# A change to a kernel

A Trainium2 kernel in raw Bass. Each change is traced through the code before it is run; then its result is given, and at the end why.

## The inputs

From the reference program:

~~~python
kernel_name = 'mk_conv_attn_hybrid_d2_conv_nchw256_r2_dcbaa4'
~~~

The reference program's inputs, by name, type and shape:

~~~text
x: float32 [4, 128, 32, 32]
L0_conv_Wq: float32 [16, 128]
L0_conv_bq: float32 [16]
L0_conv_Wk: float32 [16, 128]
L0_conv_bk: float32 [16]
L0_conv_Wv: float32 [128, 128]
L0_conv_bv: float32 [128]
L0_conv_gamma: float32 [1]
L1_attn_qkv_w: float32 [128, 2048]
L1_attn_qkv_b: float32 [2048]
L1_attn_lunchbox: float32 [128, 32]
L1_attn_proj_w: float32 [1024, 128]
L1_attn_proj_b: float32 [128]
L1_ffn_router_w: float32 [8, 128]
L1_ffn_w1: float32 [8, 341, 128]
L1_ffn_w2: float32 [8, 128, 341]
L1_ffn_w3: float32 [8, 341, 128]
~~~

## The kernel

This version passes the check below. Parts that the changes do not touch are left out, as marked.

~~~python
from contextlib import ExitStack
import concourse.bass as bass
from concourse import mybir
ALU = mybir.AluOpType
ACT = mybir.ActivationFunctionType
AX_X = mybir.AxisListType.X
F32 = mybir.dt.float32
F32R = mybir.dt.float32r
BF16 = mybir.dt.bfloat16
I32 = mybir.dt.int32
P = 128
C_IDENT = 0
# ... lines 13 to 15 left out
C_TILE = 145
# ... lines 17 to 21 left out
C_COLS = C_HIGH + 16
class Uses:
    def __init__(self, filled, drained, order):
        self.filled, self.drained = filled, drained
        self.at = {use: n for n, use in enumerate(order)}
        assert len(self.at) == len(order)
    def before(self, i, use, n=0):
        return self.at[use, i, n] + 1
    def after(self, i, use, n=0):
        return self.at[use, i, n] + 2
    def full(self, i, use, n=0):
        return self.at[use, i, n] + 1
def conv_attn_moe_kernel(nc, x, cst, tri, tokid, pad_ids, wqk, bqk, wvT, bvB, gammaB, wq, bq, lunch, wvD, bvD, wp, bpB,
                         routerT, w13, w2T, out):
    IMAGES, C, N = x.shape
    TILES = N // P
    TOKENS = IMAGES * N
    DQK = 16
    STACK = 4 * DQK
    HEADS = wp.shape[1]
    EXPERTS = routerT.shape[1]
    HID2 = w13.shape[2]
    HID = HID2 // 2
    CHUNK = -(-HID // 3)
    REGION = TOKENS + P
# ... lines 47 to 52 stand in the diff
    HALVES = 2 * IMAGES
    SLOTS8 = 8
    WORDS = [-(-tiles // SLOTS8) for _, tiles in PASSES]
    H13 = 170
    W_A = HID2 // 2 + 1
    HALF = N // 2
    VCOLS = C + 1
# ... lines 60 to 66 stand in the diff
    with ExitStack() as ctx:
        def sb(name, shape, dt=F32):
            return ctx.enter_context(nc.sbuf_tensor(name + "_sb", shape, dt))
        def psum(name, shape):
            return ctx.enter_context(nc.psum_tensor(name, shape, F32))
        def sem(name):
            return ctx.enter_context(nc.semaphore(name))
        cst_s = sb("cst_s", [P, C_COLS])
# ... lines 75 to 90 left out
        values = sb("values", [P, 2 * RING * N])
# ... lines 92 to 103 left out
        xt = sb("xt", [P, TILES, C])
# ... lines 105 to 108 left out
        probs = sb("probs", [P, TILES, N])
        rden = sb("rden", [P, TILES])
        t1 = sb("t1", [P, TILES, C])
# ... lines 112 to 116 left out
        ln1 = sb("ln1", [P, TILES, C])
# ... lines 118 to 133 left out
        t2 = sb("t2", [P, IMAGES * TILES, C])
# ... lines 135 to 143 left out
        regions = sb("regions", [P, EXPERTS + 1])
# ... lines 145 to 150 left out
        second = sb("second", [P, TILES])
        pick = sb("pick", [P, 2, TILES, EXPERTS])
        both = sb("both", [P, TILES, EXPERTS], BF16)
        place8 = sb("place8", [P, 1])
        base = sb("base", [P, EXPERTS])
        tok = sb("tok", [P, 2 * TILES], I32)
# ... lines 157 to 166 stand in the diff
        x_hi, x_lo = ([part[:, b * P:(b + 1) * P] for b in range(2)] for part in (lnT_hi, lnT_lo))
        w2_s = [wq_s[0:CHUNK, :].rearrange("p (e c) -> p e c", c=C), wvD_s[0:CHUNK], xc[0:CHUNK, :].rearrange("p (e c) -> p e c", c=C)]
        spare, used = probs[:].rearrange("p m n -> p (m n)"), [0]
        def place(cols):
            used[0] += cols
            assert used[0] <= TILES * N
            return spare[:, used[0] - cols:used[0]]
        w13_hi = place(W13).bitcast(F32R)
        x_rows = [place(XW) for _ in range(SLOTS8)]
        y_rows = [place(C) for _ in range(SLOTS8)]
        spent = v_ext[:].rearrange("p n c -> p (n c)")
# ... lines 178 to 185 stand in the diff
        loaded = {n: sem(f"{n}_loaded") for n in ("cst", "wqk", "bqk", "turn", "wv", "attn", "router", "w2", "tok")}
        x_loaded, w13_loaded, w13_parts = sem("x_loaded"), sem("w13_loaded"), sem("w13_parts")
        consts_made, pool_made = sem("consts_made"), sem("pool_made")
        K = TILES // 2
        def order_a(h):
            def next_image(i):
                return [("qk", i, 0), ("v", i, 0)] + [("scores", i, n) for n in range(TILES)] + [("rows", i, 0)]
            first = [("qk", 0, 0), ("xt", 0, 0), ("wv", 0, 0)] + [("bp", 0, 0)] * (h == 0) + [("rows", 0, 0)]
            order, last = first, IMAGES - 1
            for i in range(IMAGES):
                if i > 0:
                    order += [("turned", i - 1, 1)] * (h == 1) + [("ln2", i - 1, h)] + [("route", i - 1, 0)] * (h == 0)
                if i < last:
                    order += next_image(i + 1)
                    order += [("turned", i, 0)] * (h == 0) + [("xt", i + 1, 0)]
            if h == 0:
                order += [("turned", last, 0), ("turned", last, 1), ("ln2", last, 0), ("ln2", last, 1), ("route", last, 0), ("rank", last, 0)]
# ... lines 203 to 213 left out
        A = [Uses(sem(f"a_filled{h}"), sem(f"a_drained{h}"), order_a(h)) for h in range(2)]
        S = [Uses(sem(f"s_filled{b}"), sem(f"s_drained{b}"), order_s(b)) for b in range(2)]
# ... lines 216 to 224 left out
        xs_stored = [sem(f"xs_stored{i}") for i in range(IMAGES)]
# ... lines 226 to 229 left out
        setup, den_ready, tok_step = sem("setup"), sem("den_ready"), sem("tok_step")
# ... lines 231 to 236 left out
        gathered = [sem(f"gathered{k}") for k in range(SLOTS8)]
        scattered = [sem(f"scattered{k}") for k in range(SLOTS8)]
# ... lines 239 to 242 left out
        y_loaded = [[sem(f"y_loaded{h}_{k}") for k in range(2)] for h in range(HALVES)]
        y_added, y_turned = sem("y_added"), sem("y_turned")
        out_kept, out_stored = sem("out_kept"), sem("out_stored")
        def at_least(eng, s, value):
            if not isinstance(value, int) or value > 0:
                eng.wait_ge(s, value)
# ... lines 249 to 251 left out
        ident = cst_s[:, C_IDENT:C_IDENT + P]
        block = ctx.enter_context(nc.Block())
        @block.sync
        def _(sp):
            sp.dma_start(xc[:], x[0]).then_inc(x_loaded, 16)
            sp.dma_start(wqk_s[:], wqk).then_inc(loaded["wqk"], 16)
            sp.dma_start(vec_s[:, 0:1], bqk).then_inc(loaded["bqk"], 16)
            sp.dma_start(cst_s[:], cst).then_inc(loaded["cst"], 16)
            sp.dma_start(wvD_s[:], wvD).then_inc(loaded["turn"], 16)
            sp.dma_start(bpB_s[:], bpB).then_inc(loaded["turn"], 16)
            for dst, src in ((vec_s[:, 1:2], gammaB), (wvT_s[:], wvT), (bvB_s[:], bvB)):
                sp.dma_start(dst, src).then_inc(loaded["wv"], 16)
            for dst, src in ((wq_s[:], wq), (bq_s[:], bq), (lunch_s[:], lunch), (bvD_s[:], bvD), (wp_raw, wp)):
                sp.dma_start(dst, src).then_inc(loaded["attn"], 16)
            sp.dma_start(tri_s[:], tri).then_inc(loaded["router"], 16)
            sp.dma_start(routerT_s[:], routerT).then_inc(loaded["router"], 16)
            sp.dma_start(tok[:], tokid).then_inc(loaded["tok"], 16)
            def load_x(i):
                if i == 1:
                    sp.wait_ge(Cb[1].filled, Cb[1].full(0, "v"))
                else:
                    sp.wait_ge(A[1].filled, A[1].full(i - 1, "xt"))
                sp.dma_start(xc[:], x[bass.ds(i, 1)].rearrange("i c n -> c (i n)")).then_inc(x_loaded, 16)
            load_x(1)
            sp.wait_ge(pads_made, 1)
            sp.dma_start(xs_dram[SURPLUS:SURPLUS + EXPERTS * P, :].rearrange("(e p) c -> p e c", p=P), pads[:]).then_inc(surplus_stored, 16)
            sp.dma_start(w13_raw, w13.rearrange("p e h -> p (e h)")).then_inc(w13_loaded, 16)
            for i in range(2, IMAGES):
                load_x(i)
            last = IMAGES - 1
            sp.wait_ge(A[1].filled, A[1].full(last, "xt"))
            sp.dma_start(w2_s[2], w2T[:, 2]).then_inc(loaded["w2"], 16)
            sp.wait_ge(wv_high, 3)
            sp.dma_start(w2_s[1], w2T[:, 1]).then_inc(loaded["w2"], 16)
            sp.wait_ge(Cb[0].filled, Cb[0].full(last, "qsum"))
            sp.dma_start(w2_s[0], w2T[:, 0]).then_inc(loaded["w2"], 16)
            def load_rows(t, row):
                k = t % SLOTS8
                if t >= SLOTS8:
                    sp.wait_ge(scattered[k], scattered_value(t - SLOTS8, k))
                sp.dma_start(x_rows[k], xs_dram[bass.ds(row, P), :]).then_inc(gathered[k], 16)
            def place_pad(e):
                if e == 0:
                    sp.wait_ge(pads_placed, 1)
# ... lines 296 to 301 stand in the diff
                sp.wait_ge(tables_ready, turn + 1)
                if turn == 0:
                    sp.wait_ge(surplus_stored, 16)
                for i in (range(last - 1), (last - 1,), (last,))[turn]:
                    sp.wait_ge(xs_stored[i], 2 * TILES * 16)
                if turn == 2:
                    sp.wait_ge(pads_stored, EXPERTS * 16)
                for j in range(0, tiles, 4):
                    some = min(4, tiles - j)
                    rows = nc.values_load_multi_w_load_instructions(tables[turn][1][0:1, j:j + some], engines=[mybir.EngineType.SP],
                                                                    min_val=0, max_val=SURPLUS + (EXPERTS - 1) * P)[1]
                    for n in range(some):
# ... lines 314 to 328 stand in the diff
            def mm(bank, lhsT, rhs, start=True, stop=True):
                return nc.tensor.matmul(bank, lhsT, rhs, start=start, stop=stop)
            def project_qk(i):
                pe.wait_ge(x_loaded, i * 16 + 16)
                for h in range(2):
                    pe.wait_ge(A[h].drained, A[h].before(i, "qk"))
                    mm(bank_a[h][:, :], wqk_s[:], xc[:, h * HALF:(h + 1) * HALF]).then_inc(A[h].filled, 1)
            def project_xt(i):
                for h in range(2):
                    pe.wait_ge(A[h].drained, A[h].before(i, "xt"))
                    for j in range(4):
                        n = 4 * h + j
                        last = nc.tensor.transpose(bank_a[h][:, j * C:(j + 1) * C], xc[:, n * P:(n + 1) * P], ident)
# ... lines 342 to 348 left out
            def scores_by_query(i, n):
                if n == 0:
                    pe.wait_ge(stack_step, i * STACK_STEPS + (STACK_STEPS + 1))
                for h in range(2):
                    pe.wait_ge(A[h].drained, A[h].before(i, "scores", n))
                    mm(bank_a[h][:, :], q_stack[0:STACK, n * P:(n + 1) * P],
                       k_stack[0:STACK, h * HALF:(h + 1) * HALF]).then_inc(A[h].filled, 1)
            def max_rows(i):
                pe.wait_ge(max_step, i * MAX_STEPS + MAX_STEPS)
                for h in range(2):
                    pe.wait_ge(A[h].drained, A[h].before(i, "rows"))
# ... lines 360 to 362 left out
            def scores_by_key(i, m):
                if m == 0:
                    for h in range(2):
                        pe.wait_ge(A[h].drained, A[h].after(i, "rows"))
# ... lines 367 to 372 left out
            def weigh_values(i, n):
# ... lines 374 to 377 left out
                for m in range(TILES):
                    if n == (2 if i == 0 else 0):
                        pe.wait_ge(S[m % 2].drained, S[m % 2].after(i, "scores", m // 2))
# ... lines 381 to 387 left out
            def turn_ln1(i, h):
                pe.wait_ge(norm_step, i * NORM_STEPS + LN1_STEP // 2 * (h + 1))
                pe.wait_ge(Cb[h].drained, Cb[h].before(i, "ln1"))
                turn_half(bank_c[h], ln1, h).then_inc(Cb[h].filled, 1)
            def turn_wv():
                pe.wait_ge(loaded["turn"], 32)
# ... lines 394 to 399 left out
                nc.tensor.transpose(bank_a[0][:, 0:P], bpB_s[:], ident).then_inc(A[0].filled, 1)
# ... lines 401 to 426 left out
            def project_heads(i, pair, ks):
# ... lines 428 to 433 left out
                dst = bank_c[h][:, r * 2 * P:(r + 1) * 2 * P]
# ... lines 435 to 440 left out
            def turn_out(i, h):
                uses, bank = routing(i, h)
                pe.wait_ge(Cb[h].drained, Cb[h].after(i, "attn"))
# ... lines 444 to 448 left out
            def turn_ln2(i, h):
                uses, bank = routing(i, h)
                pe.wait_ge(norm_step, i * NORM_STEPS + LN2_STEP[h])
                pe.wait_ge(uses.drained, uses.before(i, "ln2", h))
                turn_half(bank, ln2(i), h).then_inc(uses.filled, 1)
            def route(i, h):
                uses, bank = routing(i, h)
                if h == 0:
                    pe.wait_ge(A[0].drained, A[0].before(i, "route"))
                pe.wait_ge(uses.drained, uses.after(i, "ln2", h))
# ... lines 459 to 462 left out
            def rank(i):
                uses, bank = ranking(i)
                pe.wait_ge(gate_step, i * GATE_STEPS + BOTH_STEP)
                pe.wait_ge(uses.drained, uses.before(i, "rank"))
# ... lines 467 to 474 left out
            def turn_x(t, k):
                if t == 0:
                    pe.wait_ge(A[1].drained, A[1].after(IMAGES - 2, "ln2", 1))
                at_least(pe, x_lo_ready, t)
                pe.wait_ge(gathered[k], gathered_value(t, k))
                nc.tensor.transpose(bank_a[1][:, 0:P], x_rows[k][:, 0:C], ident).then_inc(x_turned, 1)
            def hidden13(t, k, e):
                pe.wait_ge(x_lo_ready, t + 1)
                if t == 0:
                    for s in S:
                        pe.wait_ge(s.drained, s.after(IMAGES - 1, "vh", HEADS // 2 - 1))
                at_least(pe, hidden_ready, t - 1)
                hi, lo = x_hi[k % 2], x_lo[k % 2]
                for h, cols in enumerate((slice(0, W_A), slice(W_A, HID2))):
                    dst = bank_s[k % 2][:, H13 + cols.start:H13 + cols.stop]
# ... lines 490 to 492 left out
            def turn_hidden(t, k):
                pe.wait_ge(hidden_ready, t + 1)
                if t == 0:
                    pe.wait_ge(Cb[0].drained, Cb[0].after(IMAGES - 1, "attn"))
                at_least(pe, hiddenT_ready, t)
                for c in range(3):
                    last = nc.tensor.transpose(bank_c[0][0:CHUNK, c * P:(c + 1) * P], hidden[k % 2][:, c * CHUNK:(c + 1) * CHUNK], ident)
                last.then_inc(hidden_turned, 1)
            def result(t, k, e):
                pe.wait_ge(hiddenT_ready, t + 1)
                if t == 0:
                    pe.wait_ge(Cb[1].drained, Cb[1].after(IMAGES - 1, "attn"))
                at_least(pe, y_kept, t)
                for c in range(3):
                    rows = min(CHUNK, HID - c * CHUNK)
# ... lines 508 to 513 stand in the diff
                bits = (EXPERTS - 1).bit_length()
                if word == 0:
                    pe.wait_ge(tables_ready, turn + 1)
                number = nc.values_load_multi_w_load_instructions(tables[turn][0][0:1, word:word + 1], engines=[mybir.EngineType.PE],
                                                                  min_val=0, max_val=EXPERTS ** SLOTS8 - 1)[1][0]
                for j in range(min(SLOTS8, tiles - word * SLOTS8)):
                    experts[first + word * SLOTS8 + j] = (number >> (bits * j)) & (EXPERTS - 1)
            def tile(t):
                for turn, (first, tiles) in enumerate(PASSES):
                    if first <= t < first + tiles and (t - first) % SLOTS8 == 0:
                        load_experts(turn, (t - first) // SLOTS8)
                hidden13(t, t % SLOTS8, experts[t])
                if t + 2 < FFN_TILES:
                    turn_x(t + 2, (t + 2) % SLOTS8)
                if t >= 1:
                    turn_hidden(t - 1, (t - 1) % SLOTS8)
# ... lines 530 to 601 left out
            def first_scores_by_query(n):
# ... lines 603 to 605 left out
                pe.wait_ge(s.drained, s.before(0, "first", n // 2))
# ... lines 607 to 610 left out
            def weigh_first_values(m):
                pe.wait_ge(S[m % 2].drained, S[m % 2].after(0, "scores", m // 2))
# ... lines 613 to 637 left out
            image(0, first=True)
            for i in range(1, IMAGES - 1):
                image(i)
            image(IMAGES - 1, last=True)
            final = IMAGES - 1
            pe.wait_ge(hidden_cleared, 1)
            pe.wait_ge(loaded["w2"], 48)
            for t in range(1, FFN_TILES):
                tile(t)
                if t == 1:
                    turn_out(final, 1)
                    turn_ln2(final, 0)
                if t == 3:
                    turn_ln2(final, 1)
                if t == 4:
                    for h in range(2):
# ... lines 654 to 669 stand in the diff
                for h in range(2):
                    act.wait_ge(A[h].filled, A[h].full(i, "qk"))
                    act.wait_ge(stack_step, i * STACK_STEPS + 1)
                    nc.scalar.activation(qk_hi[:, h * HALF:(h + 1) * HALF], bank_a[h][:, :], ACT.Identity, bias=vec_s[:, 0:1])
                    nc.scalar.activation(qk_sum[:, h * HALF:(h + 1) * HALF], bank_a[h][:, :], ACT.Identity,
                                         bias=vec_s[:, 0:1]).then_inc(A[h].drained, 1)
            def keep_xt(i):
                for h in range(2):
                    if not isinstance(i, int) or i > 0:
                        act.wait_ge(Cb[h].drained, Cb[h].after(i - 1, "pv", K - 1))
                    act.wait_ge(A[h].filled, A[h].full(i, "xt"))
                    nc.scalar.copy(xt[:, 4 * h:4 * h + 4, :], bank_a[h][:, :].rearrange("p (n c) -> p n c", c=C)).then_inc(A[h].drained, 1)
            def max_rows(i):
                for h in range(2):
                    act.wait_ge(A[h].filled, A[h].full(i, "rows"))
                    nc.scalar.copy(q_stack[STACK:STACK + 2, h * HALF:(h + 1) * HALF],
                                   bank_a[h][STACK:STACK + 2, :]).then_inc(A[h].drained, 1)
            def exps(i, m):
                s = S[m % 2]
                act.wait_ge(s.filled, s.full(i, "scores", m // 2))
                nc.scalar.activation(probs[:, m, :], bank_s[m % 2][:, :], ACT.Exp, scale=DQK ** -0.5).then_inc(s.drained, 1)
            def split_w13(part):
                act.wait_ge(w13_loaded, 16)
                for c in Cb:
                    act.wait_ge(c.filled, c.full(IMAGES - 1, "pv", K - 1))
                nc.scalar.copy(w13_hi[:, part], w13_raw[:, part]).then_inc(w13_parts, 1)
            def keep_wv():
                for h in range(2):
# ... lines 698 to 700 left out
                    nc.scalar.copy(wv_raw[:, part], bank_a[h][:, :]).then_inc(A[h].drained, 1)
                    act.wait_ge(A[h].drained, A[h].after(0, "wv"))
                    act.sem_inc(wv_high, 1)
                act.wait_ge(A[0].filled, A[0].full(0, "bp"))
                nc.scalar.copy(bp_col[:], bank_a[0][:, 0:1]).then_inc(A[0].drained, 1)
                act.wait_ge(A[0].drained, A[0].after(0, "bp"))
# ... lines 707 to 713 left out
            def keep_ln1T(i):
                for h in range(2):
                    act.wait_ge(Cb[h].filled, Cb[h].full(i, "ln1"))
                    nc.scalar.copy(by_stride(lnT_hi, h), bank_c[h][:, :].rearrange("c (p k) -> c p k", k=HEADS)).then_inc(lnT_high, 1)
# ... lines 718 to 729 left out
            def keep_ln2T(i, h):
                uses, bank = routing(i, h)
                act.wait_ge(uses.filled, uses.full(i, "ln2", h))
                nc.scalar.copy(lnT[:, h * HALF:(h + 1) * HALF], bank[:, :]).then_inc(uses.drained, 1)
            def copy_ln2(i, h):
                act.wait_ge(norm_step, i * NORM_STEPS + LN2_STEP[h])
                nc.scalar.copy(ln2x(i)[:, 1, 4 * h:4 * h + 4, 0:C], ln2x(i)[:, 0, 4 * h:4 * h + 4, 0:C]).then_inc(ln2_copied, 1)
            def high_part(t, k):
                act.wait_ge(x_turned, t + 1)
                at_least(act, h13_ready, t - 1)
                nc.scalar.copy(x_hi[k % 2], bank_a[1][:, 0:P]).then_inc(x_hi_ready, 1)
# ... lines 741 to 767 left out
            image(0, first=True)
            for i in range(1, IMAGES - 1):
                image(i)
            image(IMAGES - 1, last=True)
            def silu(t, k):
                act.wait_ge(h13_ready, t + 1)
                at_least(act, hidden_ready, t - 1)
                nc.scalar.activation(silu1[k % 2], bank_s[k % 2][:, H13:H13 + HID], ACT.Silu).then_inc(silu_ready, 1)
            def copy_hiddenT(t, k):
                act.wait_ge(hidden_turned, t + 1)
                at_least(act, y_ready, t - 1)
                nc.scalar.copy(hiddenT[k % 2][0:CHUNK], bank_c[0][0:CHUNK, 0:3 * P].rearrange("p (k n) -> p k n", n=P)).then_inc(hiddenT_ready, 1)
            def keep_y(t, k):
                act.wait_ge(y_ready, t + 1)
# ... lines 782 to 787 stand in the diff
                if t + 2 < FFN_TILES:
                    high_part(t + 2, (t + 2) % SLOTS8)
                if t - 1 in TURNED_BY_ACT:
                    copy_hiddenT(t - 1, (t - 1) % SLOTS8)
                if t >= 2:
                    keep_y(t - 2, (t - 2) % SLOTS8)
            high_part(0, 0)
            high_part(1, 1)
            for t in range(FFN_TILES):
                tile(t)
                if t == 2:
                    keep_ln2T(last, 0)
                if t == 3:
# ... lines 801 to 811 stand in the diff
            def step(ins, s, start, n):
                ins.then_inc(s, 1)
                dve.wait_ge(s, start + n)
            def bcast_e(ap):
                return ap.unsqueeze(2).broadcast_to([P, TILES, EXPERTS])
            def make_stacks(i):
                for h in range(2):
                    dve.wait_ge(A[h].drained, A[h].after(i, "qk"))
                for k, (dst, lo) in enumerate(((q_stack, 0), (k_stack, STACK))):
                    rows = slice(lo, lo + STACK)
                    V.scalar_tensor_tensor(out=dst[0:STACK, :], in0=qk_hi[rows, :].bitcast(F32), scalar=cst_s[rows, C_LOW:C_LOW + 1],
                                           in1=qk_sum[rows, :], op0=ALU.mult, op1=ALU.add).then_inc(stack_step, 1)
            def keep_v(i):
                for h in range(2):
                    dve.wait_ge(A[h].filled, A[h].full(i, "v"))
                    V.scalar_tensor_tensor(out=v_ext[:, 4 * h:4 * h + 4, 0:C], in0=bank_a[h][:, :].rearrange("p (n c) -> p n c", c=C),
                                           scalar=vec_s[:, 1:2], in1=gbv[:].unsqueeze(1).broadcast_to([P, 4, C]),
                                           op0=ALU.mult, op1=ALU.add).then_inc(A[h].drained, 1)
            def row_max(i, n):
                for h in range(2):
                    dve.wait_ge(A[h].filled, A[h].full(i, "scores", n))
                    V.reduce_max(row_max2[:, n, h:h + 1], bank_a[h][:, :], AX_X).then_inc(A[h].drained, 1)
            def negate_max(i):
                s0 = i * MAX_STEPS
                for h in range(2):
                    if i == 0:
                        dve.wait_ge(S[h].drained, S[h].after(0, "first", K - 1))
                    else:
                        dve.wait_ge(A[h].drained, A[h].after(i, "scores", TILES - 1))
# ... lines 841 to 844 left out
                V.tensor_tensor(max_cols[:, :, STACK + 1], neg_max[:], neg_max_hi[:].bitcast(F32), ALU.subtract).then_inc(max_step, 1)
            def attended(i, n):
                c = Cb[n % 2]
                if n % 4 == 0:
                    dve.wait_ge(A[n // 4].drained, A[n // 4].after(i, "xt"))
# ... lines 850 to 853 left out
                V.scalar_tensor_tensor(out=t1[:, n, :], in0=bank_c[n % 2][:, 0:C], scalar=rden[:, n:n + 1],
                                       in1=xt[:, n, :], op0=ALU.mult, op1=ALU.add).then_inc(c.drained, 1)
            def norm_vars(i, tiles, first, eps):
                dve.wait_ge(norm_step, i * NORM_STEPS + (first + 1))
# ... lines 858 to 860 left out
                V.tensor_scalar(var_eps[:, tiles], mean_var[:, tiles, 1], eps, None, ALU.add).then_inc(norm_step, 1)
# ... lines 862 to 866 left out
            def t1_stats(i, n):
                c = Cb[n % 2]
                dve.wait_ge(c.drained, c.after(i, "pv", n // 2))
# ... lines 870 to 872 left out
            def head_weights(i):
                s0 = i * G_STEPS
                dve.wait_ge(Cb[0].filled, Cb[0].full(i, "qsum"))
                V.tensor_reduce(qsum[:], bank_c[0][:, 0:2 * HEADS].rearrange("p (h t) -> p h t", t=2), AX_X, ALU.add).then_inc(Cb[0].drained, 1)
                dve.wait_ge(Cb[0].drained, Cb[0].after(i, "qsum"))
                step(V.tensor_tensor(qsum[:], qsum[:], nbq[:], ALU.add), g_step, s0, 1)
                step(V.tensor_scalar(g_head[:], qsum[:], lunch_sum[:, 0:1], None, ALU.mult), g_step, s0, 2)
                V.tensor_tensor(g_bv[:], g_head[:], bvD_s[:], ALU.mult).then_inc(g_step, 1)
            def low_lnT(i):
                for h in range(2):
                    dve.wait_ge(lnT_high, 2 * i + h + 1)
                    V.tensor_tensor(by_stride(lnT_lo, h), bank_c[h][:, :].rearrange("c (p k) -> c p k", k=HEADS),
                                    by_stride(lnT_hi, h).bitcast(F32), ALU.subtract).then_inc(lnT_low, 1)
# ... lines 886 to 899 left out
            def linear_attended(i, h):
                uses, bank = routing(i, h)
# ... lines 902 to 909 left out
            def norm2(i, h):
                if h == 0:
# ... lines 912 to 914 left out
                    V.tensor_scalar(ln2x(i)[:, :, :, C].bitcast(I32), tok[:].rearrange("p (k n) -> p k n", k=2), float(i * N), None,
                                    ALU.add).then_inc(ids_added, 1)
# ... lines 917 to 926 left out
            def shift_logits(i):
# ... lines 928 to 931 left out
                V.tensor_tensor(logit[:], psl, bcast_e(mx), ALU.subtract).then_inc(A[0].drained, 1)
                dve.wait_ge(A[0].drained, A[0].after(i, "route"))
# ... lines 934 to 959 left out
            def keep_ranks(i):
                uses, bank = ranking(i)
# ... lines 962 to 964 left out
                dve.wait_ge(uses.filled, uses.full(i, "rank"))
                at(V.tensor_tensor(logit[:], bank[:, 0:W].rearrange("p (n e) -> p n e", e=EXPERTS),
                                   base[:].unsqueeze(1).broadcast_to([P, TILES, EXPERTS]), ALU.add))
                V.tensor_tensor(base[:], bank[:, W:W + EXPERTS], base[:], ALU.add).then_inc(uses.drained, 1)
            def set_slots(i):
                at = gate_chain(i, BOTH_STEP + 1)
                at(V.tensor_tensor(pick[:], pick[:], logit[:].unsqueeze(1).broadcast_to([P, 2, TILES, EXPERTS]), ALU.mult))
                slot_f = small[:, 6:8, :].rearrange("p k n -> p (k n)")
                at(V.tensor_reduce(slot_f, pick[:].rearrange("p k n e -> p (k n) e"), AX_X, ALU.add))
                at(V.tensor_copy(slots[:, i, :], slot_f))
            def split_w13(k):
                part = slice(4 * k * HID2, 4 * (k + 1) * HID2)
                dve.wait_ge(w13_parts, k + 1)
                V.tensor_tensor(w13_lo[:, part], w13_raw[:, part], w13_hi[:, part].bitcast(F32), ALU.subtract).then_inc(w13_low, 1)
            marks = [0]
# ... lines 980 to 1030 stand in the diff
            def multiply(t, k):
                dve.wait_ge(silu_ready, t + 1)
                at_least(dve, hidden_turned, t - 1)
                V.tensor_tensor(hidden[k % 2][:, 0:HID], silu1[k % 2], bank_s[k % 2][:, H13 + HID:H13 + HID2], ALU.mult).then_inc(hidden_ready, 1)
            def keep_hiddenT(t, k):
                dve.wait_ge(hidden_turned, t + 1)
                at_least(dve, y_ready, t - 1)
                V.tensor_copy(hiddenT[k % 2][0:CHUNK], bank_c[0][0:CHUNK, 0:3 * P].rearrange("p (k n) -> p k n", n=P)).then_inc(hiddenT_ready, 1)
            def tile(t):
                multiply(t, t % SLOTS8)
                if t + 2 < FFN_TILES:
                    low_part(t + 2, (t + 2) % SLOTS8)
                if t >= 1 and t - 1 not in TURNED_BY_ACT:
                    keep_hiddenT(t - 1, (t - 1) % SLOTS8)
            def place_pads():
                dve.wait_ge(A[0].drained, A[0].after(IMAGES - 1, "rank"))
                V.tensor_copy(pad_rows[:], base[0:1, :]).then_inc(pads_placed, 1)
# ... lines 1048 to 1136 left out
            for bank in (*A, *S, *Cb):
                dve.sem_inc(bank.drained, 1)
            dve.sem_inc(stack_step, 1)
            V.memset(ln2_rows[:], 0.0).then_inc(consts_made, 1)
            def first_high():
                for h in range(2):
                    part = slice(h * HALF, (h + 1) * HALF)
                    dve.wait_ge(A[h].drained, A[h].after(0, "qk"))
                    V.tensor_copy(qk_hi[:, part], qk_sum[:, part]).then_inc(qk_high, 1)
            def first_row_max(n):
                s = S[n % 2]
                dve.wait_ge(s.filled, s.full(0, "first", n // 2))
                V.reduce_max(row_max2[:, n, 0:1], bank_s[n % 2][:, :], AX_X).then_inc(s.drained, 1)
            def keep_first_v():
                for h in range(2):
                    dve.wait_ge(Cb[h].filled, Cb[h].full(0, "v"))
                    V.scalar_tensor_tensor(out=v_ext[:, 4 * h:4 * h + 4, 0:C], in0=bank_c[h][:, :].rearrange("p (n c) -> p n c", c=C),
                                           scalar=vec_s[:, 1:2], in1=gbv[:].unsqueeze(1).broadcast_to([P, 4, C]),
                                           op0=ALU.mult, op1=ALU.add).then_inc(Cb[h].drained, 1)
# ... lines 1156 to 1163 left out
            V.tensor_scalar(gbv[:], bvB_s[:], vec_s[:, 1:2], None, ALU.mult).then_inc(consts_made, 1)
            dve.wait_ge(consts_made, 5)
            keep_first_v()
            V.tensor_scalar(regions[:], cst_s[:, C_TILE:C_TILE + EXPERTS + 1], float(REGION), None, ALU.mult).then_inc(setup, 1)
            dve.wait_ge(setup, 1)
            dve.wait_ge(loaded["attn"], 16 * 5)
            dve.wait_ge(loaded["tok"], 16)
            V.tensor_scalar(place8[:], cst_s[:, C_ROW:C_ROW + 1], float(TILES), None, ALU.mult).then_inc(setup, 1)
# ... lines 1172 to 1178 stand in the diff
            V.tensor_scalar(lunch_sum[:], lunch_sum[:], float(max(P, lunch.shape[1])) ** -0.5, None, ALU.mult).then_inc(heads_made, 1)
            V.tensor_reduce(wp_sum[:], wp_raw.rearrange("p k c -> p c k"), AX_X, ALU.add).then_inc(heads_made, 1)
            V.tensor_copy(wp_hi[:], wp_raw).then_inc(heads_made, 1)
            dve.wait_ge(heads_made, 4)
            V.tensor_tensor(wp_lo[:], wp_raw, wp_hi[:].bitcast(F32), ALU.subtract).then_inc(heads_made, 1)
            image(0, first=True)
# ... lines 1185 to 1190 stand in the diff
                if t == 1:
                    linear_attended(last, 1)
                if t == 2:
                    norm2(last, 1)
                if t == 3:
                    count_tiles(1)
# ... lines 1197 to 1206 left out
                if t == 9:
                    set_gates(last)
                if t == 10:
                    table_rows(1)
                if t == 11:
                    table_experts(1)
# ... lines 1213 to 1232 stand in the diff
            G.memset(minus_half[:], -0.5).then_inc(pool_made, 1)
            pool.wait_ge(pool_made, 1)
            def rstds(i, which):
                tiles, step_ready = slice(4 * (which % 2), 4 * (which % 2) + 4), (3, 7, 11, 15)[which]
                pool.wait_ge(norm_step, i * NORM_STEPS + step_ready)
                G.tensor_tensor(rstd[:, tiles], var_eps[:, tiles], minus_half[:, tiles], ALU.pow).then_inc(rstd_ready, 1)
# ... lines 1239 to 1246 left out
            def image(i):
# ... lines 1248 to 1261 left out
                if 1 <= i < IMAGES - 1:
                    for m in range(1, TILES, 2):
                        pool.wait_ge(S[1].drained, S[1].after(i + 1, "scores", m // 2))
# ... lines 1265 to 1271 left out
            G.tensor_scalar(pad_id[:], cst_s[:, C_TILE:C_TILE + EXPERTS], float(P), cst_s[:, C_ROW:C_ROW + 1], ALU.mult, ALU.add).then_inc(pool_made, 1)
            pool.wait_ge(pool_made, 3)
            G.tensor_scalar(pads[:, :, C].bitcast(I32), pad_id[:], float(2 * TOKENS + EXPERTS * P), None, ALU.add).then_inc(pads_made, 1)
            pool.wait_ge(surplus_stored, 16)
            G.tensor_scalar(pads[:, :, C].bitcast(I32), pad_id[:], float(2 * TOKENS), None, ALU.add).then_inc(pool_made, 1)
            pool.wait_ge(pool_made, 4)
            pool.wait_ge(wv_high, 2)
            G.tensor_tensor(wv_lo[:], wv_raw, wv_hi[:].bitcast(F32), ALU.subtract).then_inc(wv_low, 1)
# ... lines 1280 to 1284 left out
            def scatter(t, k):
                pool.wait_ge(y_kept, t + 1)
                G.indirect_dma_start(y_dram, bass.IndirectOffsetOnAxis(ap=x_rows[k][:, C:C + 1].bitcast(I32), axis=0), y_rows[k], None).then_inc(scattered[k], 16)
# ... lines 1288 to 1296 left out
def host_layout(np, ml, d):
# ... lines 1298 to 1300 left out
    tiles = n // P
# ... lines 1302 to 1306 left out
    ident = np.eye(P, dtype=np.float32)
# ... lines 1308 to 1318 left out
    rows = np.arange(P)
# ... lines 1320 to 1327 left out
    return {
# ... lines 1329 to 1331 left out
        "wvT": f["L0_conv_Wv"].T, "bvB": np.tile(f["L0_conv_bv"], (P, 1)), "gammaB": np.tile(f["L0_conv_gamma"], (P, 1)),
# ... lines 1333 to 1360 left out
~~~

## The check

Each version is built for the chip and then run in the instruction-level simulator with its race detector on. The run must end, and the outputs must be finite and agree with the reference within bounds. A version can fail by a data race, a semaphore race, a deadlock, NaN or inf, wrong values, a read of memory that it has not written, or a refusal by the build. The simulator fills memory that was never written with NaN and refuses most reads of bytes that still belong to an earlier tile. The race detector takes semaphore waits and drains, with what follows from them, as order. Queue order serves between TensorE's matmuls and transposes, except in the row-tile case below; on another engine it does not order a compute instruction's write after an earlier compute instruction's read, whatever the distance. It also counts as data races, when nothing orders them, two engines on one PSUM bank and 32-partition quadrant, reads included; two matmuls from different row tiles of one tiling mode into one bank and quadrant; and two Pool instructions in which different Q7 cores both read or both write the same 16 partitions, the cores being counted from each operand's start partition. A wait on an engine's compute instruction covers its earlier compute instructions. Most reads of SBUF or PSUM bytes last written under another tensor's name are refused, padding included.

## Change 1, to the kernel above

~~~diff
--- before.py
+++ after.py
@@ -47,6 +47,9 @@
     FFN_TILES = 2 * TOKENS // P + EXPERTS - 1
     SURE = [-(-(2 * images * N - EXPERTS * (P - 1)) // P) for images in (IMAGES - 2, IMAGES - 1)]
     PASSES = [(0, SURE[0]), (SURE[0], SURE[1] - SURE[0]), (SURE[1], FFN_TILES - SURE[1])]
+    OLD_TILES = (TOKENS // IMAGES * (IMAGES - 1) * 2 + EXPERTS * (P - 1)) // P
+    EARLY = 2 * (IMAGES - 1)
+    ADDS_FROM = FFN_TILES - 2 * EARLY + 1
     SURPLUS = EXPERTS * REGION
     XW = C + 4
     RESULTS = 2 * TOKENS + 2 * EXPERTS * P
@@ -60,7 +63,7 @@
     RING = 4
     ROWS_FROM = 9
     PADS_AT = 17
-    TURNED_BY_ACT = [*range(4), *range(7, 17)]
+    TURNED_BY_ACT = [*range(4), *range(7, 17), *range(ADDS_FROM, FFN_TILES - 1, 2)]
     PAIRS = HEADS // 2
     xs_dram = nc.dram_tensor("xs_dram", [SURPLUS + EXPERTS * P, XW], F32, kind="Internal").ap()
     y_dram = nc.dram_tensor("y_dram", [RESULTS, C], F32, kind="Internal").ap()
@@ -157,10 +160,12 @@
         slots = sb("slots", [P, IMAGES, 2 * TILES], I32)
         counts_i = sb("counts_i", [1, EXPERTS], I32)
         n_tiles, left = sb("n_tiles", [1, EXPERTS]), sb("left", [1, EXPERTS])
-        some_ends, more_ends, ends = (sb(name, [1, EXPERTS]) for name in ("some_ends", "more_ends", "ends"))
+        SPANS = 2 * EXPERTS
+        some_ends, more_ends, most_ends, ends = (sb(name, [1, SPANS]) for name in ("some_ends", "more_ends", "most_ends", "ends"))
+        old_new, old_new_left, starts = sb("old_new", [1, SPANS]), sb("old_new_left", [1, SPANS]), sb("starts", [1, SPANS + 1])
         taken = sb("taken", [1, EXPERTS])
-        offset, jump = sb("offset", [1, EXPERTS + 1]), sb("jump", [1, EXPERTS])
-        past = sb("past", [1, max(WORDS) * SLOTS8, EXPERTS])
+        offset, jump = sb("offset", [1, SPANS + 1]), sb("jump", [1, SPANS])
+        past = ln1[0:1].rearrange("p n c -> p (n c)")
         expert_f, row_f = sb("expert_f", [1, max(WORDS) * SLOTS8]), sb("row_f", [1, max(WORDS) * SLOTS8])
         word_f = sb("word_f", [1, max(WORDS)])
         tables = [(sb(f"words{k}", [1, words], I32), sb(f"rows{k}", [1, words * SLOTS8], I32)) for k, words in enumerate(WORDS)]
@@ -178,8 +183,8 @@
         silu1 = [place(HID), spent[:, 0:HID]]
         hidden = [qk_sum[:, k * 3 * CHUNK:(k + 1) * 3 * CHUNK] for k in range(2)]
         hiddenT = [qk_hi[:].bitcast(F32)[:, k * 3 * P:(k + 1) * 3 * P].rearrange("p (k n) -> p k n", n=P) for k in range(2)]
-        y_in = probs[:].rearrange("p m n -> p (m n)").rearrange("p (h k n c) -> p h k n c", k=2, n=4, c=C)
-        y_out = [place_of[:, 4 * h:4 * h + 4, :].rearrange("p n c -> p (n c)") for place_of in (t1[:], ln1[:], spent[:, 0:TILES * C].rearrange("p (n c) -> p n c", c=C), xt[:]) for h in range(2)]
+        y_in = values[:].rearrange("p (h k n c) -> p h k n c", k=2, n=4, c=C)
+        y_out = [place_of[:, 4 * h:4 * h + 4, :].rearrange("p n c -> p (n c)") for place_of in (t1[:], ln1[:], xt[:], spent[:, 0:TILES * C].rearrange("p (n c) -> p n c", c=C)) for h in range(2)]
         bank_a = [psum(f"bank_a{h}", [P, 512]) for h in range(2)]
         bank_s = [psum(f"bank_s{h}", [P, N]) for h in range(2)]
         bank_c = [psum(f"bank_c{h}", [P, 512]) for h in range(2)]
@@ -296,6 +301,13 @@
                 row = nc.values_load_multi_w_load_instructions(pad_rows[0:1, e:e + 1], engines=[mybir.EngineType.SP], min_val=0,
                                                                max_val=EXPERTS * REGION - P)[1][0]
                 sp.dma_start(xs_dram[bass.ds(row, P), :], pads[:, e, :]).then_inc(pads_stored, 16)
+            def load_results(h):
+                for k in range(2):
+                    rows = y_dram[k * TOKENS + h // 2 * N:k * TOKENS + (h // 2 + 1) * N, :].rearrange("(p n) c -> p n c", p=P)
+                    sp.dma_start(y_in[:, h, k], rows[:, h % 2 * 4:h % 2 * 4 + 4, :]).then_inc(y_loaded[h][k], 16)
+            def store_half(h):
+                sp.wait_ge(out_kept, h + 1)
+                sp.dma_start(out[h // 2, :, h % 2 * HALF:(h % 2 + 1) * HALF], y_out[h]).then_inc(out_stored, 16)
             for c in Cb:
                 sp.wait_ge(c.filled, c.full(last, "pv", K - 1))
             for turn, (first, tiles) in enumerate(PASSES):
@@ -314,15 +326,16 @@
                         load_rows(first + j + n, rows[n])
                         if 0 <= first + j + n - PADS_AT < EXPERTS:
                             place_pad(first + j + n - PADS_AT)
+                        if 0 <= first + j + n - (OLD_TILES + SLOTS8 - 1) < EARLY:
+                            load_results(first + j + n - (OLD_TILES + SLOTS8 - 1))
+            for h in range(EARLY - 2):
+                store_half(h)
             for k in range(SLOTS8):
                 sp.wait_ge(scattered[k], scattered_value((FFN_TILES - 1 - k) // SLOTS8 * SLOTS8 + k, k))
-            for h in range(HALVES):
-                for k in range(2):
-                    rows = y_dram[k * TOKENS + h // 2 * N:k * TOKENS + (h // 2 + 1) * N, :].rearrange("(p n) c -> p n c", p=P)
-                    sp.dma_start(y_in[:, h, k], rows[:, h % 2 * 4:h % 2 * 4 + 4, :]).then_inc(y_loaded[h][k], 16)
-            for h in range(HALVES):
-                sp.wait_ge(out_kept, h + 1)
-                sp.dma_start(out[h // 2, :, h % 2 * HALF:(h % 2 + 1) * HALF], y_out[h]).then_inc(out_stored, 16)
+            for h in range(EARLY, HALVES):
+                load_results(h)
+            for h in range(EARLY - 2, HALVES):
+                store_half(h)
             sp.wait_ge(out_stored, 16 * HALVES)
         @block.tensor
         def _(pe):
@@ -508,6 +521,15 @@
                     last = mm(bank_c[1][:, 0:C], hiddenT[k % 2][0:rows, c, :],
                               w2_s[c][0:rows, bass.ds(e, 1), :].rearrange("p a c -> p (a c)"), start=(c == 0), stop=(c == 2))
                 last.then_inc(y_ready, 1)
+            def turn_results(h):
+                pe.wait_ge(y_added, 2 * h + 2)
+                if h == 0:
+                    pe.wait_ge(A[0].drained, A[0].after(IMAGES - 1, "rank"))
+                at_least(pe, out_kept, h if h < EARLY else h - 1)
+                bank = bank_a[0 if h < EARLY else h % 2]
+                for j in range(4):
+                    last = nc.tensor.transpose(bank[:, j * P:(j + 1) * P], t2[:, 4 * h + j, :], ident)
+                last.then_inc(y_turned, 1)
             experts = {}
             def load_experts(turn, word):
                 first, tiles = PASSES[turn]
@@ -654,16 +676,13 @@
                         route(final, h)
                 if t == 7:
                     rank(final)
+                if t >= ADDS_FROM + 3 and (t - ADDS_FROM - 3) % 2 == 0:
+                    turn_results((t - ADDS_FROM - 3) // 2)
             turn_hidden(FFN_TILES - 1, (FFN_TILES - 1) % SLOTS8)
             for t in (FFN_TILES - 2, FFN_TILES - 1):
                 result(t, t % SLOTS8, experts[t])
-            for h in range(HALVES):
-                pe.wait_ge(y_added, 2 * h + 2)
-                if h >= 2:
-                    pe.wait_ge(out_kept, h - 1)
-                for j in range(4):
-                    last = nc.tensor.transpose(bank_a[h % 2][:, j * P:(j + 1) * P], y_in[:, h, 0, j, :], ident)
-                last.then_inc(y_turned, 1)
+            for h in range(EARLY - 2, HALVES):
+                turn_results(h)
         @block.scalar
         def _(act):
             def stack_sums(i):
@@ -782,6 +801,9 @@
                 if not isinstance(t, int) or t >= SLOTS8:
                     act.wait_ge(scattered[k], scattered_value(t, k) - 16)
                 nc.scalar.activation(y_rows[k], bank_c[1][:, 0:C], ACT.Copy, scale=x_rows[k][:, C + 1:C + 2]).then_inc(y_kept, 1)
+            def keep_half(h):
+                act.wait_ge(y_turned, h + 1)
+                nc.scalar.copy(y_out[h], bank_a[0 if h < EARLY else h % 2][:, :]).then_inc(out_kept, 1)
             last = IMAGES - 1
             def tile(t):
                 silu(t, t % SLOTS8)
@@ -801,11 +823,12 @@
                     keep_ln2T(last, 1)
                 if t == 6:
                     gate_exps(last)
+                if t >= ADDS_FROM + 3 and (t - ADDS_FROM - 3) % 2 == 0:
+                    keep_half((t - ADDS_FROM - 3) // 2)
             for t in (FFN_TILES - 2, FFN_TILES - 1):
                 keep_y(t, t % SLOTS8)
-            for h in range(HALVES):
-                act.wait_ge(y_turned, h + 1)
-                nc.scalar.copy(y_out[h], bank_a[h % 2][:, :]).then_inc(out_kept, 1)
+            for h in range(EARLY - 2, HALVES):
+                keep_half(h)
         @block.vector
         def _(dve):
             V = nc.vector
@@ -980,51 +1003,69 @@
             def then(ins):
                 marks[0] += 1
                 step(ins, table_step, 0, marks[0])
-            def tile_ends(src):
-                sums, far = [src, some_ends, more_ends, ends], 1
+            def tile_ends(src, spans):
+                sums, far = [src, some_ends, more_ends] + [most_ends] * (spans > EXPERTS) + [ends], 1
                 for a, b in zip(sums[:-1], sums[1:]):
                     V.tensor_copy(b[:, 0:far], a[:, 0:far])
-                    then(V.tensor_tensor(b[:, far:EXPERTS], a[:, far:EXPERTS], a[:, 0:EXPERTS - far], ALU.add))
+                    then(V.tensor_tensor(b[:, far:spans], a[:, far:spans], a[:, 0:spans - far], ALU.add))
                     far *= 2
+            def tiles_begun(dst):
+                then(V.tensor_tensor(n_tiles[:], base[0:1, :], regions[0:1, 0:EXPERTS], ALU.subtract))
+                then(V.tensor_scalar(counts_i[:], n_tiles[:], float(P - 1), None, ALU.add))
+                then(V.tensor_scalar(counts_i[:], counts_i[:], P.bit_length() - 1, None, ALU.arith_shift_right))
+                then(V.tensor_copy(dst, counts_i[:]))
             def count_tiles(turn):
+                if turn == 1:
+                    tiles_begun(old_new[:, 0:EXPERTS])
                 then(V.tensor_tensor(n_tiles[:], base[0:1, :], regions[0:1, 0:EXPERTS], ALU.subtract))
-                then(V.tensor_scalar(counts_i[:], n_tiles[:], float(P - 1 if turn == 2 else 0), None, ALU.add))
+                then(V.tensor_copy(counts_i[:], n_tiles[:]))
                 then(V.tensor_scalar(counts_i[:], counts_i[:], P.bit_length() - 1, None, ALU.arith_shift_right))
                 then(V.tensor_copy(n_tiles[:], counts_i[:]))
                 if turn == 0:
                     then(V.tensor_copy(left[:], n_tiles[:]))
                 else:
                     then(V.tensor_tensor(left[:], n_tiles[:], taken[:], ALU.subtract))
-                tile_ends(left)
+                tile_ends(left, EXPERTS)
+            def count_old_and_new():
+                tiles_begun(old_new[:, EXPERTS:SPANS])
+                V.tensor_tensor(old_new_left[:, 0:EXPERTS], old_new[:, 0:EXPERTS], taken[:], ALU.subtract)
+                then(V.tensor_tensor(old_new_left[:, EXPERTS:SPANS], old_new[:, EXPERTS:SPANS], old_new[:, 0:EXPERTS], ALU.subtract))
+                tile_ends(old_new_left, SPANS)
             def table_rows(turn):
                 rows = tables[turn][1]
+                spans, last_tiles, first_rows = (SPANS, old_new, starts) if turn == 2 else (EXPERTS, n_tiles, regions)
                 T = WORDS[turn] * SLOTS8
-                tiles, wide = cst_s[0:1, C_TILE:C_TILE + T], [1, T, EXPERTS]
-                V.tensor_scalar(offset[:, EXPERTS:EXPERTS + 1], ends[:, EXPERTS - 1:EXPERTS], -1.0, None, ALU.mult)
-                then(V.tensor_tensor(offset[:, 0:EXPERTS], n_tiles[:], ends[:], ALU.subtract))
-                then(V.scalar_tensor_tensor(out=offset[:], in0=offset[:], scalar=float(P), in1=regions[0:1, :], op0=ALU.mult, op1=ALU.add))
-                V.tensor_tensor(jump[:], offset[:, 1:EXPERTS + 1], offset[:, 0:EXPERTS], ALU.subtract)
-                then(V.tensor_tensor(past[:, 0:T], tiles.unsqueeze(2).broadcast_to(wide), ends[:].unsqueeze(1).broadcast_to(wide), ALU.is_ge))
-                then(V.tensor_reduce(expert_f[:, 0:T], past[:, 0:T], AX_X, ALU.add))
-                then(V.tensor_tensor(past[:, 0:T], past[:, 0:T], jump[:].unsqueeze(1).broadcast_to(wide), ALU.mult))
-                then(V.tensor_reduce(row_f[:, 0:T], past[:, 0:T], AX_X, ALU.add))
+                tiles, wide = cst_s[0:1, C_TILE:C_TILE + T], [1, T, spans]
+                crossed = past[:, 0:T * spans].rearrange("p (t e) -> p t e", e=spans)
+                V.tensor_scalar(offset[:, spans:spans + 1], ends[:, spans - 1:spans], -1.0, None, ALU.mult)
+                then(V.tensor_tensor(offset[:, 0:spans], last_tiles[:, 0:spans], ends[:, 0:spans], ALU.subtract))
+                then(V.scalar_tensor_tensor(out=offset[:, 0:spans + 1], in0=offset[:, 0:spans + 1], scalar=float(P), in1=first_rows[0:1, 0:spans + 1],
+                                            op0=ALU.mult, op1=ALU.add))
+                V.tensor_tensor(jump[:, 0:spans], offset[:, 1:spans + 1], offset[:, 0:spans], ALU.subtract)
+                then(V.tensor_tensor(crossed, tiles.unsqueeze(2).broadcast_to(wide), ends[:, 0:spans].unsqueeze(1).broadcast_to(wide), ALU.is_ge))
+                then(V.tensor_reduce(expert_f[:, 0:T], crossed, AX_X, ALU.add))
+                then(V.tensor_tensor(crossed, crossed, jump[:, 0:spans].unsqueeze(1).broadcast_to(wide), ALU.mult))
+                then(V.tensor_reduce(row_f[:, 0:T], crossed, AX_X, ALU.add))
                 then(V.scalar_tensor_tensor(out=row_f[:, 0:T], in0=tiles, scalar=float(P), in1=row_f[:, 0:T], op0=ALU.mult, op1=ALU.add))
                 then(V.tensor_scalar(rows[:], row_f[:, 0:T], offset[:, 0:1], None, ALU.add))
             def table_experts(turn):
                 words, n_words = tables[turn][0], WORDS[turn]
                 T = n_words * SLOTS8
+                if turn == 2:
+                    then(V.tensor_scalar(row_f[:, 0:T], expert_f[:, 0:T], float(EXPERTS), float(EXPERTS), ALU.is_ge, ALU.mult))
+                    then(V.tensor_tensor(expert_f[:, 0:T], expert_f[:, 0:T], row_f[:, 0:T], ALU.subtract))
                 then(V.scalar_tensor_tensor(out=expert_f[:, 0:T], in0=expert_f[:, 0:T], scalar=float(EXPERTS - 1),
                                             in1=cst_s[0:1, C_DIGIT:C_DIGIT + T], op0=ALU.min, op1=ALU.mult))
                 then(V.tensor_reduce(word_f[:, 0:n_words], expert_f[:, 0:T].rearrange("p (g k) -> p g k", k=SLOTS8), AX_X, ALU.add))
                 V.tensor_copy(words[:], word_f[:, 0:n_words]).then_inc(tables_ready, 1)
             def take_tiles(turn):
-                then(V.tensor_tensor(some_ends[:], left[:], ends[:], ALU.subtract))
-                then(V.tensor_scalar(some_ends[:], some_ends[:], float(PASSES[turn][1]), 0.0, ALU.add, ALU.max))
-                then(V.tensor_tensor(some_ends[:], some_ends[:], left[:], ALU.min))
+                then(V.tensor_tensor(some_ends[:, 0:EXPERTS], left[:], ends[:, 0:EXPERTS], ALU.subtract))
+                then(V.tensor_scalar(some_ends[:, 0:EXPERTS], some_ends[:, 0:EXPERTS], float(PASSES[turn][1]), 0.0, ALU.add, ALU.max))
+                then(V.tensor_tensor(some_ends[:, 0:EXPERTS], some_ends[:, 0:EXPERTS], left[:], ALU.min))
                 if turn == 0:
-                    then(V.tensor_copy(taken[:], some_ends[:]))
+                    then(V.tensor_copy(taken[:], some_ends[:, 0:EXPERTS]))
                 else:
-                    then(V.tensor_tensor(taken[:], taken[:], some_ends[:], ALU.add))
+                    then(V.tensor_tensor(taken[:], taken[:], some_ends[:, 0:EXPERTS], ALU.add))
             def low_part(t, k):
                 dve.wait_ge(x_hi_ready, t + 1)
                 V.tensor_tensor(x_lo[k % 2], bank_a[1][:, 0:P], x_hi[k % 2].bitcast(F32), ALU.subtract).then_inc(x_lo_ready, 1)
@@ -1172,7 +1213,9 @@
             V.tensor_scalar(nbq[:], bq_s[:], float(N), None, ALU.mult).then_inc(heads_made, 1)
             V.tensor_reduce(lunch_sum[:], lunch_s[:], AX_X, ALU.add).then_inc(setup, 1)
             V.tensor_copy(base[:], regions[:, 0:EXPERTS]).then_inc(setup, 1)
-            dve.wait_ge(setup, 4)
+            V.tensor_copy(starts[:, 0:EXPERTS], regions[0:1, 0:EXPERTS])
+            V.tensor_copy(starts[:, EXPERTS:SPANS + 1], regions[0:1, :]).then_inc(setup, 1)
+            dve.wait_ge(setup, 5)
             for k in range(2):
                 V.tensor_scalar(tok[:, k * TILES:(k + 1) * TILES], cst_s[:, C_TILE:C_TILE + TILES], place8[:, 0:1], float(k * TOKENS),
                                 ALU.add, ALU.add).then_inc(consts_made, 1)
@@ -1185,6 +1228,11 @@
             for i in range(1, IMAGES - 1):
                 image(i)
             image(IMAGES - 1, last=True)
+            def add_up(j):
+                h, k = j // 2, j % 2
+                dve.wait_ge(y_loaded[h][k], 16)
+                at_least(dve, y_added, j)
+                V.tensor_tensor(t2[:, 4 * h:4 * h + 4, :], t2[:, 4 * h:4 * h + 4, :], y_in[:, h, k], ALU.add).then_inc(y_added, 1)
             last = IMAGES - 1
             for t in range(1, FFN_TILES):
                 tile(t)
@@ -1213,20 +1261,16 @@
                 if t == 12:
                     take_tiles(1)
                 if t == 13:
-                    count_tiles(2)
+                    count_old_and_new()
                 if t == 15:
                     table_rows(2)
                 if t == 16:
                     table_experts(2)
+                if t >= ADDS_FROM:
+                    add_up(t - ADDS_FROM)
             keep_hiddenT(FFN_TILES - 1, (FFN_TILES - 1) % SLOTS8)
-            def add_up(h):
-                for k, other in enumerate((t2[:, 4 * h:4 * h + 4, :], y_in[:, h, 1])):
-                    dve.wait_ge(y_loaded[h][k], 16)
-                    V.tensor_tensor(y_in[:, h, 0], y_in[:, h, 0], other, ALU.add).then_inc(y_added, 1)
-                    if k == 0:
-                        dve.wait_ge(y_added, 2 * h + 1)
-            for h in range(HALVES):
-                add_up(h)
+            for j in range(FFN_TILES - ADDS_FROM, 2 * HALVES):
+                add_up(j)
         @block.gpsimd
         def _(pool):
             G = nc.gpsimd
~~~

### Trace

1. Hunks in order.
   - Constants: OLD_TILES, EARLY and ADDS_FROM are added.
   - TURNED_BY_ACT gains `range(ADDS_FROM, FFN_TILES - 1, 2)`.
   - Small tables: `ends` and its kin are widened to SPANS, `old_new`, `old_new_left` and `starts` are new, and `past` moves into `ln1`.
   - `y_in` moves from `probs` to `values`. In `y_out`, `xt` and `spent` swap places.
   - SP: `load_results` runs inside the gather loop, and stores are split around the final scatter waits.
   - PE: `turn_results` on `bank_a`, with waits on `y_added` and `out_kept`.
   - ACT: `keep_half`, incrementing `out_kept`.
   - DVE: tables for old and new spans, `setup` count 4 to 5, and `add_up(j)` now summing into `t2`.

2. Sizes. `bank_a` is 512 wide with HALF = N // 2, so N = 1024 and TILES = 8; four tiles of C fill 512, so C = 128. `y_out` has eight entries for HALVES, so IMAGES = 4. Three doubling steps in the old `tile_ends` fit EXPERTS = 8. Then TOKENS = 4096, FFN_TILES = 64 + 7 = 71, SURE = [25, 41] and PASSES = (0,25), (25,16), (41,30). OLD_TILES = (6144 + 1016) // 128 = 55, EARLY = 6, ADDS_FROM = 71 - 12 + 1 = 60.

3. TURNED_BY_ACT adds 60, 62, 64, 66, 68. ACT takes those in `tile(t)` and DVE skips them through `t - 1 not in TURNED_BY_ACT`. Could two engines' increments of `hiddenT_ready` mix? `turn_hidden(t)` waits for `hiddenT_ready` at t before it increments `hidden_turned`, so copy t + 1 cannot start before copy t is counted. Closed.

4. Table space: `past` as a separate tensor was 32 * 8 * 4 = 1024 B, while the widened and new rows add about 420 B, so space shrinks. In `ln1[0:1]` the largest view is 32 * 16 = 512 of 1024 columns. The turn 1 and 2 uses at t = 10 and t = 15 come after `linear_attended(last, 1)` at t = 1. The place of the turn 0 call in `image` is left out, so its overlap with live `ln1` cannot be judged.

5. Table arithmetic. `tile_ends(…, 16)` goes through far = 1, 2, 4, 8 using `most_ends`, ending in `ends`. Spans 0..7 hold old tiles less those taken; spans 8..15 hold tiles begun by the last image. A row is 128 * (tile + last_tiles - ends) + starts, and `starts` repeats the regions with `regions[8]` at index 16, giving the surplus row. The expert is the span minus 8 when it is at least 8, so span 16 becomes 8 and is capped to 7. The two `starts` copies and their increment raise `setup` to 5, matching `dve.wait_ge(setup, 5)`. Values hold.

6. Early reads of `y_dram`. `load_results(0)` follows `load_rows(62)`, which waited for tile 54's scatter; loads 55 to 61 waited for tiles 47 to 53, and earlier loads for the rest. So tiles 0..54 have landed, 55 tiles, the bound on tiles with old tokens. The last early load, h = 5, comes at t = 67. Closed for the data.

7. `y_in` in `values`: 8 * 2 * 4 * 128 = 8192 columns against 2 * 4 * 1024 = 8192. `probs` stays busy with `w13_hi`, `x_rows` and `y_rows`, so the move is needed. Its earlier readers lie in left-out lines. PE reads issued before `result(54)` are covered, since SP waits on the scatter that follows `y_kept` and `y_ready`.

8. `y_out` order. `silu1[1]` occupies `spent[:, 0:HID]` until tile 69. Halves 6 and 7 now use `spent`. `keep_half(6)` waits for `y_turned` 7, which follows `y_added` 14, which DVE counts after its last `multiply`. Closed.

9. Could the early adds hang? `add_up(0)` on DVE at t = 60 needs SP's load at 62, which needs tile 54 scattered; ACT keeps tile 54 at t = 56. In general j needs tile 54 + j // 2, behind DVE's t = 60 + j. PE turns h = 0, 1, 2, 3 at t = 63, 65, 67, 69; h = 3 needs `y_added` 8, made at DVE t = 67. SP's `store_half(0..3)` needs only `out_kept` 4. No cycle.

10. `bank_a` in `turn_results`: `bank = bank_a[0 if h < EARLY else h % 2]`. Halves 0..5 all use bank_a[0]; in the loop bank_a[1] serves `turn_x`. For h = 0 the wait on `A[0].after(IMAGES - 1, "rank")` covers the last gate reader. For h = 1..5 the wait is `out_kept` >= h, so half h - 1 has been copied out. These close.

11. For h = 6 the bank is h % 2 = 0, bank_a[0] again, last holding half 5. The wait is `at_least(pe, out_kept, h if h < EARLY else h - 1)`, giving 5. `out_kept` comes only from `keep_half`, so 5 means halves 0..4 were copied. `keep_half(5)` makes it 6. Is the copy of half 5 ordered before the transposes of half 6 in some other way?

12. The other wait is `pe.wait_ge(y_added, 14)`. DVE's `add_up(12)` and `add_up(13)` wait for `y_loaded[6][0..1]` and earlier `y_added`, never for `out_kept`. SP issues `load_results(6)` after `store_half(0..3)`, whose highest wait is `out_kept` 4, and after all scatters. The last scatter follows ACT's `keep_y(70)`, but `keep_half(4)` and `keep_half(5)` come after `keep_y` in ACT's stream. `store_half(4)` and `store_half(5)` come after the SP load. No path leads from the end of `keep_half(5)` to `turn_results(6)`.

13. So PE may write all of bank_a[0] while ACT executes `nc.scalar.copy(y_out[5], bank_a[0][:, :])`. The Trainium skill's PSUM page says a TensorE write and a ScalarE access on one bank and quadrant at once is a collision, with no hardware arbitration. The bytes are also the same, so it is a plain write against read too. Likely latency of the loads for half 6 is not order for a detector that takes waits as order.

14. h = 7 uses bank_a[1] with `out_kept` 6; its earlier users, `high_part` and `low_part`, are ordered through DVE's adds. PE reads `t2` for half h after `y_added` 2h + 2, and nothing writes it later. Closed.

15. Weighing: the tables, early loads and queue progress hold on the printed lines. The one fault found is structural: six halves share bank_a[0], but the seventh waits as if banks alternated, one count short. It neither hangs nor necessarily changes values, so the first report should be an unordered PE write of half 6 against the ACT read of half 5. The left-out placement of table turn 0 adds a smaller risk of the same class.

Verdict before the run: it fails with a data race (chance of passing: 5 in 100).

### Result

The version failed with a data race.

~~~text
PsumBankConflict: PSUM bank conflict (core 0): PE WRITE(bank_a0) and the earlier Activation READ(bank_a0) both use PSUM bank 0, partitions 0-31, and nothing orders them: the earlier instruction is Activation instruction #377 and engine PE is only synchronized with Activation instructions through #376.
Prior Instruction I-7768 : ACT TensorCopy wait:S[y_turned]>=6 out=[dt.float32@xt_sb_set+512:[[1024, 128], [1, 512]]] in=[dt.float32@bank_a0_set:[[512, 128], [1, 512]]]  update:S[out_kept]++1
Current Instruction I-6770 :  PE Matmult wait:S[out_kept]>=5 out=[dt.float32@bank_a0_set:[[512, 128], [1, 128]]] in=[dt.float32@cst_s_sb_set:[[434, 128], [1, 128]], dt.float32@t2_sb_set+3072:[[4096, 128], [1, 128]]] start_tensor_calc=True stop_tensor_calc=True is_transpose=True tile_size=(128, 128) tile_position=(0, 0) 
~~~

## Trying a fix

Steps 11 to 13 found it. `t2_sb_set+3072` is half 6 (4 * 6 * 128), admitted by `out_kept` >= 5. The unordered read, `y_turned` >= 6 into `xt_sb_set+512`, is `keep_half(5)`, Activation #377. Half 6 must wait for 6; half 7 already does.

~~~diff
--- before.py
+++ after.py
@@ -526,5 +526,5 @@
                 if h == 0:
                     pe.wait_ge(A[0].drained, A[0].after(IMAGES - 1, "rank"))
-                at_least(pe, out_kept, h if h < EARLY else h - 1)
+                at_least(pe, out_kept, h if h <= EARLY else h - 1)
                 bank = bank_a[0 if h < EARLY else h % 2]
                 for j in range(4):
~~~

With `out_kept` >= 6 the copy of half 5 is ordered before PE refills `bank_a[0]`. Half 7 keeps its count of 6 and its own bank. No cycle arises: `keep_half(5)` needs only `y_turned` 6, which PE raises before `turn_results(6)`. Only the last two halves follow, and their waits on the printed lines hold. What remains is a wrong value, or a fault in a left-out line, that the early stop hid. Chance of passing: 90 in 100.

The patched version passed the check.

The run confirms that waiting for `out_kept` 6 at h = 6 ends the conflict, and that no further fault lay behind it for the checker; the patched version was not run on a chip. The patch cures the fault. It gives up only the overlap of half 6's transposes with the copy of half 5, which share `bank_a[0]`.

## Why change 1 failed

The deciding rule is in the message: two engines unordered on one PSUM bank and quadrant. The Trainium skill's PSUM page calls a TensorE write during a ScalarE read a hardware error, with wrong data read. A chip is exposed, since no wait orders the two there either. Before the change, `bank_a[h % 2]` alternated throughout, so `out_kept` >= h - 1 covered half h - 2, the last user of that bank.

The trace in hindsight. The forecast of a data race was right, and steps 11 to 13 decided it. Recounted, these numbers hold: 71 tiles, OLD_TILES 55, ADDS_FROM 60, 8192 columns for `y_in`, 420 B of table growth. Step 4's doubt about `past` in `ln1` at turn 0, and step 7's about earlier readers of `values`, rested on left-out lines; the patched version keeps both placements and passes, which settles them for the checker only.

To carry over. When a loop over alternating PSUM banks gets a first part that stays on one bank, recount the wait at the switch: each iteration after it must be ordered, by its own wait or through other waits, after the last use by another engine of the bank it actually takes.
